# A change to a kernel

A Trainium2 kernel in raw Bass. Each change is traced through the code before it is run; then its result is given, and at the end why.

## The kernel

This version passes the check below. Parts that the changes do not touch are left out, as marked.

~~~python
from contextlib import ExitStack
import numpy as np
import concourse.bass as bass
from concourse import mybir
F32 = mybir.dt.float32
BF16 = mybir.dt.bfloat16
ALU = mybir.AluOpType
ACT = mybir.ActivationFunctionType
AX = mybir.AxisListType
P = 128
B, L, D = 8, 512, 256
KD = D // P
TT = L // P
NH, DH = 16, 64
QT = NH // 2
QW = NH * DH
SCALE = 8.0
NEG = float(-np.finfo(np.float32).max)
MASKED = -1.0e30
BIAS_W = L + P - 1
H2, CH, NC4 = 4, 32, 4
NCH = L // CH
E1, M1 = 8, 128
S1 = 256
E2, M2 = 16, 64
S2W = 512
G2 = 4
DELTA_PAD = 8
class Chain:
    def __init__(self, eng, sem):
        self.eng, self.sem, self.n = eng, sem, 0
    def __call__(self, ins):
        self.n += 1
        ins.then_inc(self.sem, 1)
        self.eng.wait_ge(self.sem, self.n)
def clear(nc, sems):
    def clear_part(eng, i):
        for s in sems[i::5]:
            eng.sem_clear(s)
    with nc.Block() as block:
        @block.sync
        def _(sp):
            clear_part(sp, 0)
        @block.tensor
        def _(pe):
            clear_part(pe, 1)
        @block.scalar
        def _(act):
            clear_part(act, 2)
        @block.vector
        def _(dve):
            clear_part(dve, 3)
        @block.gpsimd
        def _(pool):
            clear_part(pool, 4)
def space(nc, ctx, prefix):
    sems = []
    def sb(name, shape, dt=F32):
        return ctx.enter_context(nc.sbuf_tensor(f"{prefix}_{name}", shape, dt))
    def bank(name, dt=F32):
        return ctx.enter_context(nc.psum_tensor(f"{prefix}_{name}", [P, 2048 // (2 if dt == BF16 else 4)], dt))
    def sem(name):
        s = ctx.enter_context(nc.semaphore(f"{prefix}_{name}"))
        sems.append(s)
        return s
    return sb, bank, sem, sems
def row(ap, n):
    return bass.AP(tensor=ap.tensor, offset=ap.offset, ap=[[0, P], [1, n]])
def delta_inputs(nc, ctx, a, sem):
    def sb(name, shape):
        return ctx.enter_context(nc.sbuf_tensor(f"d_{name}", shape, F32))
    NG = 2 * H2 + 1
    F32R = mybir.dt.float32r
    w_high = ctx.enter_context(nc.sbuf_tensor("d_wqkv_high", [P, KD, 3 * D], F32R))
    with nc.sbuf_tensor("d_wqkv", [P, KD, 3 * D], F32) as wqkv:
        pass
    w_low = ctx.enter_context(nc.sbuf_tensor("d_wqkv_low", [P, KD, 3 * D], F32R))
# ... lines 78 to 81 left out
         "side": sb("side", [P, 2, P]), "eye16": sb("eye16", [P, CH // 2, CH // 2]), "corner": sb("corner", [P, CH]),
# ... lines 83 to 97 left out
def mixture_inputs(nc, ctx, a, sem):
    def sb(name, shape):
        return ctx.enter_context(nc.sbuf_tensor(f"m_{name}", shape, F32))
    t = {"routers": sb("routers", [P, KD, E1 + E2]), "wg": sb("wg", [DH, E1]), "cond": sb("cond", [DH, B]),
         "x_turn": sb("x_turn", [P, TT, D])}
    loads = [(t["routers"][:, :, 0:E1], a["L0_cond2_wt"]), (t["routers"][:, :, E1:], a["L0_ffn_router_w"]),
             (t["wg"][:], a["L0_cond2_wg"]), (t["cond"][:], a["c_cond"])]
    t["in"], t["x_in"], t["loads"] = sem("mixture_in"), sem("mixture_x_in"), loads
    return t
def attention_phase(nc, a, ident, delta, mixture, hT_out, bias_rows, hT_dram, inv_dram, weight_rows):
    QK_LAG, PV_LAG, S_SLOTS, PT_SLOTS = 2, 4, 5, 4
    BM_SLOTS, BM_LEAD = 6, 5
    NT = B * TT
    F32R = mybir.dt.float32r
    with ExitStack() as ctx:
        sb, bank, sem, sems = space(nc, ctx, "a")
        turn = sb("turn", [P, P])
        QKVN = QW + 2 * DH + NH
# ... lines 116 to 152 left out
        with ExitStack() as over:
            def mlp(name, shape):
                return over.enter_context(nc.sbuf_tensor(f"r_{name}", shape, F32))
# ... lines 156 to 169 left out
        S = sb("S", [P, S_SLOTS, L])
        PT = sb("PT", [P, PT_SLOTS, L])
# ... lines 172 to 182 left out
        LATE = slice(2 * NH, 2 * NH + NH // 2)
# ... lines 184 to 190 left out
        SB = [bank(f"S{i}") for i in range(2)]
        TB = [bank(f"T{i}") for i in range(2)]
        OB = [bank(f"O{i}") for i in range(2)]
        FB = [bank(f"F{i}") for i in range(2)]
# ... lines 195 to 201 left out
        N_MLP, N_MLP_REST, N_NULL, N_REST = 3, 6, 4, 9
        rows_out = sem("rows_out")
        NARROW = 4
# ... lines 205 to 224 left out
        SLOTS = {"stat": -28, "xn": -21, "xT": -17, "q0": -16, "q1": -16, "kv": -14, "ss": -13, "qn": -11, "kT": -8,
# ... lines 226 to 228 left out
        LATER = {"PE": {}, "DVE": {"qT2": 3, "qT0": 1, "scale1": -1, "weigh1": -1, "diff1": 1, "scale0": 1, "weigh0":
                 1}, "ACT": {"qT3": 2, "diff1": 1, "qT1": -1, "xT": -1, "hT": 1, "qs1": 1}, "POOL": {"ostat": -2,
                 "qs0": -2, "stat": 3, "qn": -1, "ss": 1}, "SP": {}}
        BACK = ("diff0", "weigh0", "wT0", "diff1", "scale0", "weigh1", "pnT", "scale1", "outp", "ostat", "hn", "hT")
# ... lines 233 to 249 left out
        FILLS = {"xT": 1, "q0": 1, "q1": 0, "kv": 0, "qT0": 0, "qT1": 0, "qT2": 0, "qT3": 1, "kT": 0, "pnT": 1,
                 "outp": 1, "hT": 0, "wT0": 0, "nullo": 0, "wide0": 0, "wide1": 1}
        filling, before, held = {}, {}, [[], []]
# ... lines 253 to 257 left out
        def drained(name, t, n):
            return {"xT": [(s["xnT_low"], t + 1)], "q0": [(s["q_ready"], 2 * t + 1)],
                    "q1": [(s["q_ready"], 2 * t + 2)], "kv": [(s["kv_ready"], 3 * t + 3), (s["sq_ready"], 3 * t + 3)],
                    "qT0": [(s["qT_act"], 2 * t + 1)], "qT1": [(s["qT_dve"], 2 * t + 1)],
                    "qT2": [(s["qT_act"], 2 * t + 2)], "qT3": [(s["qT_dve"], 2 * t + 2)],
                    "kT": [(s["kT_read"], t + 1)],
                    "wT0": [(s["weightT_ready"], t + 1)],
                    "pnT": [(s["pnrT_ready"], t + 1)], "outp": [(s["hn_ready"], t + 1)],
                    "hT": [(s["hT_ready"], t + 1)], "nullo": [(s["null_out_ready"], 1)],
                    "wide0": [(s["wide0_ready"], t + 1)], "wide1": [(s["wide1_ready"], t + 1)]}[name]
        DVE_HEADS = {5, 13, 15}
        def evac_by_dve(n):
            return n % NH in DVE_HEADS
        def count_dve(n):
            return n // NH * len(DVE_HEADS) + sum(h <= n % NH for h in DVE_HEADS)
        def width(n):
            return P * (n // NH % TT + 1)
        OWN, NULL = slice(0, QW + 2 * DH), slice(QW + 2 * DH, QKVN)
        W_NARROW = L - P
        null_flat = o[:].rearrange("p a d -> p (a d)")
        null_cols = null_flat.rearrange("p (k n) -> p k n", n=P)
        def toeplitz(i, cols):
            n = NH // NARROW
            return bass.AP(tensor=bias_rows.tensor, offset=i * n * (BIAS_W + 1) + cols.start,
                           ap=[[1, P], [BIAS_W + 1, n], [1, cols.stop - cols.start]])
        def load_bias(eng, i, cols, landed):
            n = NH // NARROW
            eng.dma_start(bias[:, i * n:(i + 1) * n, cols], toeplitz(i, cols)).then_inc(landed[i], 16)
        N_SPLITS = 6
        def split_part(n):
            return (slice(None), n // 3, slice(n % 3 * D, (n % 3 + 1) * D))
        NARROW_COLS, WIDE_COLS = slice(W_NARROW, L), slice(0, W_NARROW)
        with nc.Block() as block:
            @block.sync
            def _(sp):
                def load_x(t):
                    b, i = divmod(t, TT)
                    sp.dma_start(x[:, i], a["x"][b, i * P:(i + 1) * P, :]).then_inc(x_in[i], 16)
                def load_mask(b):
                    sp.dma_start(mask_in[b % 2][:], row(a["mask"][b, :], L)).then_inc(mask_loaded[b % 2], 16)
# ... lines 298 to 358 left out
            def wait_evac(eng, n):
                if evac_by_dve(n):
                    eng.wait_ge(s["probsT_dve"], count_dve(n))
                else:
                    eng.wait_ge(s["probsT_act"], n + 1 - count_dve(n))
            @block.tensor
            def _(pe):
                def unread(n, o=OB[1]):
                    words = ident[:].bitcast(BF16)
                    for _ in range(n):
                        pe.matmul(o[:, :].rearrange("p (a n) -> p a n", a=2), words[:, 0:P],
                                  words.unsqueeze(1).broadcast_to([P, 2, 2 * P]), start=True, stop=True)
                def fill(name, t, n=None):
                    n = FILLS[name] if n is None else n
                    if before[name, t]:
                        step, tile = before[name, t]
                        for sm, value in drained(step, tile, n):
                            pe.wait_ge(sm, value)
                    return FB[n]
# ... lines 378 to 526 left out
            def _(dve):
                link = Chain(dve, dve_chain)
                def filled(name, t):
                    dve.wait_ge(full[FILLS[name]], filling[name, t])
                    return FB[FILLS[name]]
# ... lines 532 to 546 left out
                def scale(t, i):
                    dve.wait_ge(weight_in[i], 32 * (t + 1))
                    dve.wait_ge(s["pv_done"], NH // 2 * t + 4 * (i + 1))
                    if t > 0:
                        dve.wait_ge(full[FILLS["outp"]], filling["outp", t - 1])
                    dve.tensor_tensor(oT[:, 4 * i:4 * i + 4].rearrange("p a n -> p (a n)"), OB[i][:, :], weight[:, i],
                                      ALU.mult).then_inc(s["o_scaled"], 1)
                link(dve.memset(rows[:, L:], NEG))
                for name, t in order("DVE"):
                    if name == "mlp":
# ... lines 557 to 571 left out
                        link(last)
                        dve.tensor_scalar(h_ve[:], h_mv[:, :, 1], 1e-5, None, ALU.add).then_inc(s["mlp_var"], 1)
                    elif name == "gain":
                        if t == 0:
# ... lines 576 to 590 left out
                    elif name == "nullk":
                        dve.wait_ge(null_in, 16 * N_NULL)
                        link(dve.tensor_tensor(sq[:, 0], nullk[:], nullk[:], ALU.mult))
                        link(dve.tensor_reduce(nulln[:, 0:1], sq[:, 0], AX.X, ALU.add))
                        dve.tensor_scalar(nulln[:, 0:1], nulln[:, 0:1], 1e-24, None, ALU.max).then_inc(s["null_sum"], 1)
                        dve.wait_ge(s["null_norm"], 1)
                        link(dve.tensor_scalar(nullk[:], nullk[:], nulln[:, 1:2], SCALE, ALU.mult, ALU.mult))
# ... lines 598 to 639 left out
                    elif name == "stat":
# ... lines 641 to 644 left out
                        link(dve.bn_aggr(mv[:], stats[:]))
                        dve.tensor_scalar(ve[:], mv[:, 1:2], 1e-5, None, ALU.add).then_inc(s["x_var"], 1)
                    elif name == "xn":
                        dve.wait_ge(s["x_rstd"], t + 1)
# ... lines 649 to 659 left out
                    elif name == "ss":
# ... lines 661 to 663 left out
                        link(dve.tensor_reduce(ss[:], sq[:], AX.X, ALU.add))
                        dve.tensor_scalar(ss[:], ss[:], 1e-24, None, ALU.max).then_inc(s["ss_ready"], 1)
                    elif name in ("qT1", "qT3"):
                        f = filled(name, t)
# ... lines 668 to 670 left out
                    elif name == "kT":
# ... lines 672 to 677 left out
                        if t > 0:
                            dve.wait_ge(s["kT_ready"], t)
                        dve.tensor_scalar(kf[:], f[:, 0:P], kscale[:, 2:3], None, ALU.mult).then_inc(s["kT_read"], 1)
                        dve.wait_ge(s["kT_read"], t + 1)
                        link(dve.tensor_copy(high, kf[:]))
# ... lines 683 to 706 left out
                    elif name == "ostat":
# ... lines 708 to 711 left out
                        link(dve.bn_aggr(mv2[:], stats2[:]))
                        dve.tensor_scalar(ve2[:], mv2[:, 1:2], 1e-5, None, ALU.add).then_inc(s["out_var"], 1)
                    elif name == "hn":
                        dve.wait_ge(s["out_rstd"], t + 1)
# ... lines 716 to 726 left out
                def filled(name, t):
                    act.wait_ge(full[FILLS[name]], filling[name, t])
                    return FB[FILLS[name]]
# ... lines 730 to 940 left out
def rank_below(dve, link, out, vals, lower, gt, ge, n_rows, n, k):
    other = vals.unsqueeze(2).broadcast_to([P, n_rows, n, n])
    own = vals.unsqueeze(3).broadcast_to([P, n_rows, n, n])
    g = gt[:, 0:n_rows * n * n].rearrange("p (r e f) -> p r e f", e=n, f=n)
    q = ge[:, 0:n_rows * n * n].rearrange("p (r e f) -> p r e f", e=n, f=n)
    dve.tensor_tensor(g, other, own, ALU.is_gt)
    link(dve.tensor_tensor(q, other, own, ALU.is_ge))
    link(dve.tensor_tensor(q, q, lower[:, 0:n, 0:n].unsqueeze(1).broadcast_to([P, n_rows, n, n]), ALU.mult))
    link(dve.tensor_tensor(g, g, q, ALU.max))
    link(dve.tensor_reduce(out, g, AX.X, ALU.add))
    link(dve.tensor_scalar(out, out, float(k), None, ALU.is_lt))
def mixtures_phase(nc, a, ident, mixture, kept_sems, x1_out, x1_dram, w_dram, out):
    F32R = mybir.dt.float32r
    with ExitStack() as ctx:
        sb, bank, sem, sems = space(nc, ctx, "m")
# ... lines 956 to 958 left out
        NI = (N1, N2)
        NE = (E1, E2)
        SHARED = (N1S, N2S)
        router_w = [[sb(f"router{m}{j}", [P, KD, P], F32R) for j in range(2)] for m in range(2)]
        def split_in_place(name, shape):
            high = sb(f"{name}_high", shape, F32R)
            with nc.sbuf_tensor(f"m_{name}_given", shape, F32) as given:
                pass
            return high, sb(f"{name}_low", shape, F32R), given
# ... lines 968 to 972 left out
        GB = [bank(f"G{i}") for i in range(2)]
        UB = [bank(f"U{i}") for i in range(2)]
        YB = [bank(f"Y{i}") for i in range(2)]
        MB = bank("M")
        N_LATE = 2
# ... lines 978 to 985 left out
        CUTS = ((0, 2, 6, N1), (0, 4, 8, N2))
# ... lines 987 to 1011 left out
        NU = len(units)
        w_in = [[[sem(f"w{m}{part}{s}_in") for s in range(2)] for part in range(3)] for m in range(2)]
        w_high = sem("w_high")
        w_low_dve = sem("w_low_dve")
        w_low_pool = sem("w_low_pool")
        BY_DVE = 10
        def split_done(eng, m, part, s):
            last = max(u for u in range(NU) if units[u][:3] == (m, part, s))
            if last < BY_DVE:
                eng.wait_ge(w_low_dve, last + 1)
            else:
                eng.wait_ge(w_low_pool, last + 1 - BY_DVE)
        G_SLOTS, H_SLOTS = 3, 2
        in0 = [sb(f"in0{j}", [P, KD, L], F32R) for j in range(2)]
        in1 = [[sb(f"in1{s}{j}", [P, KD, L], F32R) for j in range(2)] for s in range(2)]
        lgT = sb("lgT", [E2, L])
        lg = sb("lg", [P, TT, E1])
        mx = sb("mx", [P, TT])
        ex = sb("ex", [P, TT, E2])
        sc = sb("sc", [P, TT, E2])
        sbias = sb("sbias", [P, TT, E2])
        sel = sb("sel", [P, TT, E2])
        gsum = sb("gsum", [P, TT, G2])
        gsel = sb("gsel", [P, TT, G2])
        goff = sb("goff", [P, TT, G2])
        wsum = sb("wsum", [P, TT])
        w = sb("w", [P, TT, E2])
        rest = sb("rest", [P, TT, E2])
        wT = [sb(f"wT{i}", [E2, L]) for i in range(2)]
        W_SLOTS = 4
        spread = sb("spread", [P, W_SLOTS, L])
        gt = sb("gt", [P, TT * E1 * E1])
        ge = sb("ge", [P, TT * E1 * E1])
        hid = sb("hid", [P, G_SLOTS, L])
        hid_part = [sb(f"hid_part{j}", [P, H_SLOTS, L], F32R) for j in range(2)]
        outT = sb("outT", [P, KD, L])
        res = sb("res", [P, TT, D])
        x_ahead = mixture["x_in"]
        res_in = [sem(f"res_in{i}") for i in range(2)]
        res_out = [sem(f"res_out{i}") for i in range(2)]
        turned = sem("turned")
# ... lines 1053 to 1060 left out
        wT_psum = sem("wT_psum")
        wT_ready = sem("wT_ready")
        gate_psum = sem("gate_psum")
        up_psum = sem("up_psum")
        wT_out = sem("wT_out")
        spread_in = [sem(f"spread{i}_in") for i in range(W_SLOTS)]
        gate_active = sem("gate_active")
# ... lines 1068 to 1076 left out
        GROUPS = [(0, 0)]
# ... lines 1078 to 1080 left out
        NG = len(GROUPS)
        FIRST = [sum(NI[m] for m, _ in GROUPS[:g]) for g in range(NG + 1)]
        ITEMS = [(g, m, b, i) for g, (m, b) in enumerate(GROUPS) for i in range(NI[m])]
        NQ = len(ITEMS)
        AT = {mb: g for g, mb in enumerate(GROUPS)}
        FIRST_IN = [in1[1] if b == 1 else in0 for b in range(B)]
        TERMS = [(i, j, k) for k in range(KD) for i, j in ((0, 0), (0, 1), (1, 0))]
        SIDE, PARTS, W_AT = {}, {}, {}
        def side(q, *steps):
            SIDE.setdefault(q, []).extend(steps)
        def route_from(g, q):
            m = GROUPS[g][0]
            for n, part in enumerate(("spread", "choose", "weigh") if m == 0 else
                                     ("scores", "groups", "choose0", "choose1", "choose2", "choose3", "weigh")):
                PARTS.setdefault(q + n, []).append((part, g))
        side(-1, ("turn", 0, 0), ("turn", 0, 1), *[("split", u) for u in range(5)], ("logits", 0), ("rows", 0))
        SPLIT_AT = {0: range(5, 10), 3: range(10, 12), 4: range(12, 15)}
        SPLIT_AT.update({5 + n: range(15 + n, 16 + n) for n in range(NU - 15)})
        assert max(SPLIT_AT) < 2 * N1
        PARTS[-1] = [(part, 0) for part in ("spread", "choose", "weigh")]
        for g, (m, b) in enumerate(GROUPS):
            q0 = FIRST[g]
            W_AT[g] = q0 + (0 if g < 2 else 2 if g in (2, NG - 1) else -1)
            side(W_AT[g], ("weights", g))
            if g == 0:
                side(q0 + 3, ("turn", 1, 0))
                side(q0 + 4, ("turn", 1, 1))
                side(q0 + 5, ("logits", 1))
                side(q0 + 6, ("rows", 1))
                route_from(1, q0 + 6)
            elif m == 0 and b == 1:
                side(q0 + 2, ("logits", g + 1))
                side(q0 + 3, ("rows", g + 1))
                for n, part in ((3, "scores"), (5, "groups"), (6, "choose0"), (8, "choose1"), (9, "choose2"),
                                (10, "choose3"), (11, "weigh")):
                    PARTS.setdefault(q0 + n, []).append((part, g + 1))
            elif m == 0:
                side(q0 + 4, ("back", b - 2, 0))
                side(q0 + 5, ("back", b - 2, 1))
            elif b < B - 2:
                side(q0 + 2, ("turn", b + 2, 0))
                side(q0 + 3, ("turn", b + 2, 1))
                side(q0 + 4, ("logits", g + 1))
                side(q0 + 5, ("rows", g + 1))
                route_from(g + 1, q0 + 6)
                side(q0 + 8, ("logits", g + 2))
                side(q0 + 9, ("rows", g + 2))
                for n, part in ((10, "scores"), (11, "groups"), (13, "choose0"), (15, "choose1"), (17, "choose2"),
                                (19, "choose3"), (20, "weigh")):
                    PARTS.setdefault(q0 + n, []).append((part, g + 2))
            elif b == B - 2:
                side(q0 + 4, ("logits", g + 1))
                side(q0 + 5, ("rows", g + 1))
                route_from(g + 1, q0 + 6)
            else:
                side(q0 + 4, ("back", b - 1, 0))
                side(q0 + 5, ("back", b - 1, 1))
        side(NQ + 2, ("back", B - 1, 0), ("back", B - 1, 1))
        for q, us in SPLIT_AT.items():
            side(q, *[("split", u) for u in us])
        QS = range(-1, NQ + 3)
        FILLS = [s for q in QS for s in SIDE.get(q, ()) if s[0] != "split"]
        def nth(step):
            same = [s for s in FILLS if s[0] == step[0]]
            return same.index(step) + 1
        def n_exps(g):
            return [s[1] for s in FILLS if s[0] == "rows"].index(g) + 1
        def n_shifted(g):
            return sum(GROUPS[s[1]][0] == 0 for s in FILLS[:FILLS.index(("rows", g)) + 1] if s[0] == "rows")
        def m_bank_free(eng, step):
            n = FILLS.index(step)
            if n == 0:
                return
            last = FILLS[n - 1]
            if last[0] == "turn":
                eng.wait_ge(in0_low, nth(last))
            elif last[0] == "logits":
                eng.wait_ge(lgT_ready, nth(last))
            elif last[0] == "rows" and GROUPS[last[1]][0] == 0:
# ... lines 1160 to 1162 left out
            elif last[0] == "weights":
                eng.wait_ge(wT_ready, nth(last))
            else:
                eng.wait_ge(res_ready, nth(last))
        def routed(q):
            g, m, b, i = ITEMS[q]
            return i >= SHARED[m]
        def n_routed(q):
            return sum(routed(j) for j in range(q + 1))
        W_LOADS = {}
        for q in range(NQ):
            if routed(q):
                W_LOADS.setdefault(max(q - W_SLOTS + 1, W_AT[ITEMS[q][0]] + 1), []).append(q)
        assert all(at < qs[0] for at, qs in W_LOADS.items())
        def n_spread(q):
            return sum(1 + ITEMS[j][1] for j in range(q + 1) if routed(j) and (n_routed(q) - n_routed(j)) % W_SLOTS == 0)
        def n_y_act(g):
            return sum((KD, 1)[m] for m, _ in GROUPS[:g + 1])
        def taken_at(q):
            return FIRST.index(q - 1) - 1 if q - 1 in FIRST[1:] else None
        with nc.Block() as block:
            @block.sync
            def _(sp):
                def rows_of(dram, b, half_of):
                    return dram[b, half_of * 2 * P:(half_of + 1) * 2 * P, :].rearrange("(t p) d -> p t d", p=P)
                def load_turn(b):
                    sp.wait_ge(turned, 2 * b)
                    sp.dma_start(x_turn[:], x1_dram[b].rearrange("(t p) d -> p t d", p=P)).then_inc(x_ahead, 16)
                for u, (m, part, s, _, src, dst) in enumerate(units):
                    if u == NU // 2:
                        load_turn(1)
                    sp.dma_start(dst, src).then_inc(w_in[m][part][s], 16)
                sp.wait_ge(x1_out, 16 * B)
                for half_of in range(2):
                    sp.dma_start(res[:, 2 * half_of:2 * half_of + 2], rows_of(x1_dram, 0, half_of))\
                      .then_inc(res_in[half_of], 16)
                load_turn(2)
                for b in range(B):
                    if b + 3 < B:
                        load_turn(b + 3)
                    for half_of in range(2):
                        sp.wait_ge(res_ready, 2 * b + half_of + 1)
                        sp.dma_start(rows_of(out, b, half_of), res[:, 2 * half_of:2 * half_of + 2])\
                          .then_inc(res_out[half_of], 16)
                    for half_of in range(2):
                        sp.wait_ge(res_out[half_of], 16 * (b + 1))
                        if b + 1 < B:
                            sp.dma_start(res[:, 2 * half_of:2 * half_of + 2], rows_of(x1_dram, b + 1, half_of))\
                              .then_inc(res_in[half_of], 16)
            @block.tensor
            def _(pe):
                def unread(n):
                    rows = ident[:].bitcast(BF16)
                    for _ in range(n):
                        pe.matmul(YB[1][:, :].rearrange("p (a n) -> p a n", a=2), rows[:, 0:P],
                                  rows.unsqueeze(1).broadcast_to([P, 2, 2 * P]), start=True, stop=True)
                def turn(b, k):
                    if (b, k) == (0, 1):
                        unread(5)
                    pe.wait_ge(x_ahead, 16 * (b + 1))
                    m_bank_free(pe, ("turn", b, k))
                    for t in range(TT):
                        last = pe.transpose(MB[:, t * P:(t + 1) * P], x_turn[:, t, k * P:(k + 1) * P], ident[:])
                    last.then_inc(turned, 1)
                def logits(g):
                    m, b = GROUPS[g]
                    x = in1[b % 2] if m else FIRST_IN[b]
# ... lines 1230 to 1244 left out
                def rows(g):
                    n = NE[GROUPS[g][0]]
                    if g == 0:
                        unread(2)
                    pe.wait_ge(lgT_ready, nth(("logits", g)))
                    for t in range(TT):
                        last = pe.transpose(MB[:, t * n:(t + 1) * n], lgT[0:n, t * P:(t + 1) * P], ident[0:n, 0:n])
                    last.then_inc(rows_psum, 1)
                def weights_turned(g):
                    n = NE[GROUPS[g][0]]
                    pe.wait_ge(w_ready, nth(("weights", g)))
                    m_bank_free(pe, ("weights", g))
                    for t in range(TT):
                        last = pe.transpose(MB[0:n, t * P:(t + 1) * P], w[:, t, 0:n], ident[:])
                    last.then_inc(wT_psum, 1)
                def back(b, half_of):
                    pe.wait_ge(y_act, n_y_act(AT[1, b]))
                    pe.wait_ge(y_dve, n_y_act(AT[1, b]))
                    m_bank_free(pe, ("back", b, half_of))
                    for tt in range(2):
                        t = 2 * half_of + tt
                        for k in range(KD):
                            last = pe.transpose(MB[:, tt * D + k * P:tt * D + (k + 1) * P],
                                                outT[:, k, t * P:(t + 1) * P], ident[:])
                    last.then_inc(rows_back, 1)
                def project(q):
# ... lines 1271 to 1278 left out
                    if b == 0 and item in CUTS[m]:
                        split_done(pe, m, CUTS[m].index(item), 0)
                    if q >= 2:
                        pe.wait_ge(gate_active, q - 1)
                    for dst, wts, psum in ((GB, gate, gate_psum), (UB, up, up_psum)):
# ... lines 1284 to 1288 left out
                        last.then_inc(psum, 1)
                def project_down(q):
                    g, m, b, item = ITEMS[q]
                    pe.wait_ge(hid_high, q + 1)
                    pe.wait_ge(hid_low, q + 1)
                    if b == 0 and item in CUTS[m]:
                        split_done(pe, m, CUTS[m].index(item), 1)
                    if item == 0 and g > 0:
                        pe.wait_ge(y_act, n_y_act(g - 1))
                        pe.wait_ge(y_dve, n_y_act(g - 1))
                    for k in range(KD):
                        for i, j in ((0, 0), (0, 1), (1, 0)):
                            last = pe.matmul(YB[k][:, :], down[m][j][:, item, k * P:(k + 1) * P],
                                             hid_part[i][:, q % H_SLOTS], start=item == 0 and i + j == 0,
                                             stop=item == NI[m] - 1 and i == 1)
                    last.then_inc(hid_used, 1)
                pe.wait_ge(*loaded)
                pe.matmul(YB[0][0:E1, 0:B], wg[:], cond[:], start=True, stop=True).then_inc(cond_psum, 1)
                for q in QS:
                    if 0 <= q < NQ:
                        project(q)
                    for step in SIDE.get(q, ()):
                        if step[0] == "split":
                            continue
                        if step[0] == "turn":
                            turn(*step[1:])
                        elif step[0] == "logits":
                            logits(step[1])
                        elif step[0] == "rows":
                            rows(step[1])
                        elif step[0] == "weights":
                            weights_turned(step[1])
                        else:
                            back(*step[1:])
                    if 0 <= q - 2 < NQ:
                        project_down(q - 2)
            @block.scalar
            def _(act):
                def high(q):
                    if routed(q):
                        act.wait_ge(weighted, n_routed(q))
                    else:
                        act.wait_ge(mult_up, q + 1)
                    if q >= H_SLOTS:
                        act.wait_ge(hid_used, q - H_SLOTS + 1)
                    act.copy(hid_part[0][:, q % H_SLOTS], hid[:, q % G_SLOTS]).then_inc(hid_high, 1)
                late = [(lower[:], a["c_lower"]), (cb[:], row(a["L0_ffn_correction_bias"], E2))]
                assert len(late) == N_LATE
                for dst, src in late:
                    act.dma_start(dst, src).then_inc(loaded_late, 16)
                for q in QS:
                    if 0 <= q < NQ:
                        act.wait_ge(gate_psum, q + 1)
                        if q >= G_SLOTS:
                            act.wait_ge(hid_low, q - G_SLOTS + 1)
                        act.activation(hid[:, q % G_SLOTS], GB[q % 2][:, :],
                                       (ACT.Copy, ACT.Silu)[ITEMS[q][1]]).then_inc(gate_active, 1)
                    for step in SIDE.get(q, ()):
# ... lines 1347 to 1350 left out
                        elif step[0] == "turn":
                            act.wait_ge(turned, nth(step))
                            act.copy(FIRST_IN[step[1]][0][:, step[2]], MB[:, :]).then_inc(in0_high, 1)
                        elif step[0] == "logits":
                            m, b = GROUPS[step[1]]
                            act.wait_ge(logits_psum, nth(step))
                            if m == 0:
                                act.activation(lgT[0:E1, :], MB[0:E1, :], ACT.Identity, scale=0.5,
                                               bias=condg[:, b:b + 1]).then_inc(lgT_ready, 1)
                            else:
                                act.copy(lgT[:, :], MB[0:E2, :]).then_inc(lgT_ready, 1)
                        elif step[0] == "rows":
                            m, b = GROUPS[step[1]]
# ... lines 1364 to 1367 left out
                                act.activation(ex[:, :, 0:E1], lg[:], ACT.Exp).then_inc(exps_ready, 1)
                            else:
                                act.wait_ge(rows_psum, nth(step))
                                act.activation(ex[:], MB[:, 0:TT * E2].rearrange("p (t e) -> p t e", e=E2), ACT.Exp,
                                               scale=-1.0).then_inc(exps_ready, 1)
                    if 0 <= q - 1 < NQ:
                        high(q - 1)
                    for step in SIDE.get(q, ()):
                        if step[0] == "weights":
                            g = step[1]
                            n = NE[GROUPS[g][0]]
                            act.wait_ge(wT_ready, nth(step))
                            act.dma_start(w_dram[g % 2, 0:n], wT[g % 2][0:n]).then_inc(wT_out, 16)
                    for at in W_LOADS.get(q, ()):
                        g, m, b, item = ITEMS[at]
                        slot = (n_routed(at) - 1) % W_SLOTS
                        act.wait_ge(wT_out, 16 * nth(("weights", g)))
                        if n_routed(at) > W_SLOTS:
                            act.wait_ge(weighted, n_routed(at) - W_SLOTS)
                        for e in range(1 + m):
                            part = slice(e * M2, e * M2 + M2) if m else slice(0, P)
                            one = w_dram[g % 2, (1 + m) * (item - SHARED[m]) + e, :]
                            act.dma_start(spread[part, slot], bass.AP(tensor=one.tensor, offset=one.offset,
                                                                      ap=[[0, part.stop - part.start], [1, L]]))\
                               .then_inc(spread_in[slot], 16)
                    g = taken_at(q)
                    if g is not None:
                        m, b = GROUPS[g]
                        act.wait_ge(hid_used, FIRST[g + 1])
                        if m == 0:
                            for k in range(KD):
# ... lines 1399 to 1404 left out
            def _(pool):
                for m in range(2):
                    for j in range(2):
                        pool.memset(router_w[m][j][:].bitcast(F32), 0.0).then_inc(zeroed, 1)
                for q in range(NQ):
                    for u in SPLIT_AT.get(q, ()):
                        if u >= BY_DVE:
                            high_w, low_w, given_w = units[u][3]
                            pool.wait_ge(w_high, u + 1)
                            pool.tensor_tensor(low_w, given_w, high_w.bitcast(F32), ALU.subtract)\
                                .then_inc(w_low_pool, 1)
                    pool.wait_ge(hid_high, q + 1)
                    if q >= H_SLOTS:
                        pool.wait_ge(hid_used, q - H_SLOTS + 1)
                    pool.tensor_tensor(hid_part[1][:, q % H_SLOTS], hid[:, q % G_SLOTS],
                                       hid_part[0][:, q % H_SLOTS].bitcast(F32), ALU.subtract).then_inc(hid_low, 1)
            @block.vector
            def _(dve):
                link = Chain(dve, dve_chain)
                def spread_rows(v, n):
                    return v.unsqueeze(2).broadcast_to([P, TT, n])
                def in_groups(v):
                    return v.rearrange("p t (g e) -> p (t g) e", g=G2)
                def of_group(v):
                    return v.rearrange("p t g -> p (t g)").unsqueeze(2).broadcast_to([P, TT * G2, E2 // G2])
                def route(part, g):
                    m = GROUPS[g][0]
# ... lines 1432 to 1465 left out
                def weigh(q):
                    h = hid[:, q % G_SLOTS]
                    dve.wait_ge(mult_up, q + 1)
                    slot = (n_routed(q) - 1) % W_SLOTS
                    dve.wait_ge(spread_in[slot], 16 * n_spread(q))
                    dve.tensor_tensor(h, h, spread[:, slot], ALU.mult).then_inc(weighted, 1)
                dve.wait_ge(*loaded)
                dve.wait_ge(zeroed, 4)
                for m, cols in ((0, slice(0, E1)), (1, slice(E1, E1 + E2))):
                    n = NE[m]
                    dve.tensor_copy(router_w[m][0][:, :, 0:n], routers[:, :, cols]).then_inc(routers_high, 1)
# ... lines 1477 to 1480 left out
                dve.wait_ge(cond_psum, 1)
                link(dve.tensor_scalar(condg[:], YB[0][0:E1, 0:B], 0.5, None, ALU.mult))
                for q in QS:
                    if 0 <= q < NQ:
                        h = hid[:, q % G_SLOTS]
                        dve.wait_ge(gate_active, q + 1)
                        if ITEMS[q][1] == 0:
# ... lines 1488 to 1492 left out
                    for step in SIDE.get(q, ()):
# ... lines 1494 to 1498 left out
                        elif step[0] == "turn":
                            dve.wait_ge(in0_high, nth(step))
                            dve.tensor_tensor(FIRST_IN[step[1]][1][:, step[2]], MB[:, :], FIRST_IN[step[1]][0][:, step[2]].bitcast(F32),
                                              ALU.subtract).then_inc(in0_low, 1)
                        elif step[0] == "rows" and GROUPS[step[1]][0] == 0:
                            psum = MB[:, 0:TT * E1].rearrange("p (t e) -> p t e", e=E1)
                            dve.wait_ge(rows_psum, nth(step))
                            if n_exps(step[1]) > 1:
                                dve.wait_ge(exps_ready, n_exps(step[1]) - 1)
                            link(dve.tensor_reduce(mx[:], psum, AX.X, ALU.max))
                            dve.tensor_tensor(lg[:], psum, spread_rows(mx[:], E1), ALU.subtract).then_inc(shifted, 1)
                        elif step[0] == "weights":
                            g = step[1]
                            n = NE[GROUPS[g][0]]
                            dve.wait_ge(wT_psum, nth(step))
                            dve.tensor_copy(wT[g % 2][0:n], MB[0:n, :]).then_inc(wT_ready, 1)
                        elif step[0] == "back":
                            b, half_of = step[1:]
                            ts = slice(2 * half_of, 2 * half_of + 2)
                            dve.wait_ge(res_in[half_of], 16 * (b + 1))
                            dve.wait_ge(rows_back, nth(step))
                            r = res[:, ts].rearrange("p t d -> p (t d)")
                            dve.tensor_tensor(r, MB[:, :], r, ALU.add).then_inc(res_ready, 1)
                    g = taken_at(q)
                    if g is not None:
                        m, b = GROUPS[g]
                        if m == 0:
                            for k in range(KD):
# ... lines 1527 to 1529 left out
                        else:
                            dve.wait_ge(hid_used, FIRST[g + 1])
                            if b > 0:
                                dve.wait_ge(rows_back, 2 * b)
# ... lines 1534 to 1539 left out
def pieces(table):
    for r in range(-1, B + 3):
        for name, i, lag in table:
            if 0 <= r - lag < B and not (name == "fast" and r - lag < (B - 3 if i >= NCH - 4 else B - 2)) and not (name == "hold" and r - lag < B - 1):
                yield name, i, r - lag
def delta_phase(nc, a, ident, delta, mixture, hT_out, sem, x1_out, hT_dram, xg_dram, low_dram, inv_dram, x1_dram):
    PAD = DELTA_PAD
    NG = 2 * H2 + 1
    NX, IN, F, R, K = -1, 0, 1, 2, 3
    HALF = CH // 2
    with ExitStack() as ctx:
        sb, bank, _, _ = space(nc, ctx, "d")
        wsm, smb, conv, frac, cos, sin, rot, mixw, strict, causal, chunk_of, side, eye16, corner, wo, onw, x = (
            delta[n] for n in ("wsm", "smb", "conv", "frac", "cos", "sin", "rot", "mixw", "strict", "causal",
                               "chunk_of", "side", "eye16", "corner", "wo", "onw", "x"))
# ... lines 1555 to 1588 left out
        AT = sb("AT", [P, HALF, HALF])
# ... lines 1590 to 1592 left out
        Z = sb("Z", [P, TT, H2, CH])
# ... lines 1594 to 1600 left out
        MT = sb("MT", [P, NC4, TT, 2, DH])
        S = sb("S", [P, 4, 2, DH])
# ... lines 1603 to 1608 left out
        OB = [bank(f"O{i}") for i in range(2)]
        SB = bank("state")
        RING = [bank(f"R{i}") for i in range(5)]
# ... lines 1612 to 1692 left out
        NS = NCH - 1
        DENSER = {("M", 2): 1, ("M", 3): 2, ("M", 0): 1, ("Z", 0): 2, ("TZ", 0): 2}
        WARM = {("z", 0, 0): 12, ("proj", 0, 0): 6, ("qkT", 0, 0): 50, ("gram", 0, 1): 10, ("qkT", 1, 0): 16, ("qkT", 2, 0): 6, ("qkT", 3, 0): 3, ("gram", 0, 0): 9,
                ("z", 0, 1): 22, ("Z", 0, 0): 58, ("qkT", 0, 1): 8, ("qkT", 1, 1): 5}
        N_FAST = {**{(B - 1, i): 1 for i in range(NCH)}, **{(B - 2, i): 3 for i in range(NCH)},
                  **{(B - 3, i): 3 for i in range(NCH - 4, NCH)}}
        TERMS = [(j, s, k) for j, s in ((0, 0), (1, 0), (0, 1)) for k in range(KD)]
        PE_ROUND = [
# ... lines 1701 to 1716 left out
        ACT_ROUND = [
# ... lines 1718 to 1730 left out
        DVE_ROUND = [
# ... lines 1732 to 1746 left out
        POOL_ROUND = [
# ... lines 1748 to 1750 left out
        INV_STEPS = [range(1, 8), range(8, HALF - 1)]
        RINGED = {"fast", "hold", "proj", "gates", "mixer", "z", "v", "qkT", "gram", "attn", "uw", "gm", "qp", "M", "onT", "core", "Z", "TZ"}
        def drained(name, i, b):
            return {"fast": None, "hold": None, "proj": (proj_ready, 6 * b + i + 1), "gates": (gates_read, b + 1),
                    "mixer": (frac_sums, TT * b + i + 1), "z": (zm_ready, TT * b + i + 1),
                    "v": (vb_ready, 2 * b + i + 1), "qkT": (qkT_ready, TT * b + i + 1),
                    "gram": (low_ready, 2 * b + i + 1), "attn": (attn_ready, 4 * b + i + 1),
                    "uw": (uw_ready, TT * b + i + 1), "gm": (gm_ready, b + 1), "qp": (qp_ready, 2 * b + i + 1),
                    "M": (M_ready, 4 * b + [n for k, n, _ in ACT_ROUND if k == "M"].index(i) + 1 if name == "M" else 0),
                    "onT": (onT_ready, 2 * b + i + 1), "core": (x1_ready, 2 * b + i + 1),
                    "Z": (Z_ready, b + 1), "TZ": (inv_ready, b + 1)}[name]
        place, before = {}, {}
# ... lines 1763 to 1770 left out
        def M_count(b, c):
            return drained("M", c, b)[1]
        with nc.Block() as block:
            @block.sync
            def _(sp):
                for r_ in range(B + 3):
                    bi, bf, bk = r_, r_ - 1, r_ - 3
                    if bi < B - 1:
                        if bi > 0:
                            sp.wait_ge(mix_ready, KD * bi)
                            sp.wait_ge(proj_psum, 6 * bi)
                            sp.wait_ge(gates_psum, bi)
                        if bi == 0:
                            for i in range(TT):
                                sp.wait_ge(hT_out[i], 16 * B)
                        sp.dma_start(h[(bi + 1) % 2][:, :, PAD:], hT_dram[bi + 2]).then_inc(h_in[(bi + 1) % 2], 16)
                    if bi == B:
                        sp.wait_ge(x1_out, 16)
                        sp.dma_start(mixture["x_turn"][:], x1_dram[0].rearrange("(t p) d -> p t d", p=P))\
                          .then_inc(mixture["x_in"], 16)
                    if 0 <= bf < B:
                        sp.wait_ge(turned, bf + 1)
                        if bf > 1:
                            sp.wait_ge(inv_in, 16 * (bf - 1))
                        for s in range(2):
                            part, own_rows = slice(s * DH, (s + 1) * DH), slice(s * HALF, (s + 1) * HALF)
                            sp.dma_start(inv_dram[bf % 2, :, :, :, own_rows, own_rows].rearrange("t h c j i -> (t h c) j i"),
                                         AT[part]).then_inc(AT_out, 16)
                        sp.wait_ge(AT_out, 32 * (bf + 1))
                        if bf > 0:
                            sp.wait_ge(inv_ready, bf)
                        sp.dma_start(TT1[:].rearrange("p t h i -> p (t h) i"),
                                     inv_dram[bf % 2].rearrange("t h c j i -> (c j) (t h) i")).then_inc(inv_in, 16)
                    if 0 <= bk < B:
                        if bk > 0:
                            sp.wait_ge(x1_out, 16 * bk)
                        sp.wait_ge(xg_out, 16 * (bk + 1))
                        sp.dma_start(x1[:].rearrange("p t d -> p (t d)"), xg_dram[bk, :, :]).then_inc(xd_in, 16)
                    if 0 <= bk < B:
                        sp.wait_ge(x1_ready, 2 * (bk + 1))
                        sp.dma_start(x1_dram[bk].rearrange("(t p) d -> p t d", p=P), x1[:]).then_inc(x1_out, 16)
                    if bi < B:
                        sp.wait_ge(low_ready, 2 * (bi + 1))
                        sp.dma_start(low_dram[bi].rearrange("t h c i j -> (c i) (t h) j"),
                                     low[:].rearrange("p t h j -> p (t h) j")).then_inc(low_out, 16)
                        sp.wait_ge(low_out, 16 * (bi + 1))
                        if bi > 0:
                            sp.wait_ge(turned, bi)
                        for s in range(2):
                            part, own_rows = slice(s * DH, (s + 1) * DH), slice(s * HALF, (s + 1) * HALF)
                            sp.dma_start(A0[part], low_dram[bi, :, :, :, own_rows, own_rows].rearrange("t h c i j -> (t h c) i j"))\
                              .then_inc(A_in, 16)
                    if 0 <= bf < B:
                        sp.wait_ge(xg_ready, TT * (bf + 1))
                        sp.dma_start(xg_dram[bf, :, :], xg[:].rearrange("p t d -> p (t d)")).then_inc(xg_out, 16)
                        if bf + 1 < B:
                            sp.dma_start(x[:], a["x"][bf + 1].rearrange("(t p) d -> p t d", p=P)).then_inc(x_in, 16)
            @block.tensor
            def _(pe):
                def fill(name, i, b):
                    if before[name, i, b]:
                        pe.wait_ge(*before[name, i, b])
                    o = RING[place[name, i, b]]
                    unread(o, 2 if (name, b) == ("qkT", 2) else WARM.get((name, i, b), DENSER.get((name, i), 0)))
                    return o
                def unread(o, n, at=0):
                    rows = causal[:].bitcast(mybir.dt.bfloat16)
                    for _ in range(n):
                        pe.matmul(o[:, at:].rearrange("p (a n) -> p a n", a=2), rows[:, 0:P],
                                  rows[:, 0:(L - at) // 2].unsqueeze(1).broadcast_to([P, 2, (L - at) // 2]), start=True, stop=True)
# ... lines 1841 to 2046 left out
                def input_high(b):
                    if b == 0:
                        act.wait_ge(delta["h0_in"], 16)
                    else:
                        act.wait_ge(h_in[b % 2], 16 * ((b + 1) // 2))
                        act.wait_ge(proj_psum, 6 * b)
                    act.copy(h_part[0][:], h[b % 2][:, :, PAD:]).then_inc(h_high, 1)
# ... lines 2054 to 2153 left out
            def _(dve):
                link = Chain(dve, dve_chain)
                def input_low(b):
                    dve.wait_ge(h_high, b + 1)
                    dve.tensor_tensor(h_part[1][:], h[b % 2][:, :, PAD:], h_part[0][:].bitcast(F32),
                                      ALU.subtract).then_inc(h_low, 1)
# ... lines 2160 to 2164 left out
                link(dve.tensor_reduce(own[:], frac[:, :, :, 1], AX.X, ALU.add))
                dve.tensor_scalar(own[:], own[:], 2.0, None, ALU.add).then_inc(own_ready, 1)
                dve.wait_ge(rot_ready, 1)
                for t in range(TT):
# ... lines 2169 to 2174 left out
                for name, i, b in pieces(DVE_ROUND):
# ... lines 2176 to 2228 left out
                    elif name == "rss":
                        n = TT * b + i
                        dve.wait_ge(rsq_ready, n + 1)
                        link(dve.tensor_reduce(rss[:, i % 2], rsq[:], AX.X, ALU.add))
                        dve.tensor_scalar(rss[:, i % 2], rss[:, i % 2], 1e-6, None, ALU.add).then_inc(rss_ready, 1)
                    elif name == "qk":
                        n, j = TT * b + i, 1 + b % 3
# ... lines 2236 to 2418 left out
def bass_adaln(nc, a, out, scratch):
    with ExitStack() as ctx:
        _, _, sem, sems = space(nc, ctx, "s")
        ident = ctx.enter_context(nc.sbuf_tensor("s_ident", [P, P], F32))
        mixture = mixture_inputs(nc, ctx, a, sem)
        hT_out = [sem(f"hT_out{i}") for i in range(TT)]
        x1_out = sem("x1_out")
        with ExitStack() as until_delta:
            delta = delta_inputs(nc, until_delta, a, sem)
            attention_phase(nc, a, ident, delta, mixture, hT_out, scratch["bias_rows"], scratch["hT"], scratch["inv"],
                            scratch["weight_rows"])
            delta_phase(nc, a, ident, delta, mixture, hT_out, sem, x1_out, scratch["hT"], scratch["xg"], scratch["low"],
                        scratch["inv"], scratch["x1"])
        mixtures_phase(nc, a, ident, mixture, sems, x1_out, scratch["x1"], scratch["w"], out)
def kernel(**inputs):
# ... lines 2434 to 2461 left out
    side = _np.zeros((P, 2, P), _np.float32)
# ... lines 2463 to 2476 left out
    for n, v in arrays.items():
        a[n] = nc.dram_tensor(f"in_{n}", v.shape, _mybir.dt.from_np(v.dtype), kind="ExternalInput").ap()
        fed[f"in_{n}"] = v
    out = nc.dram_tensor("out", [B, L, D], _mybir.dt.float32, kind="ExternalOutput").ap()
# ... lines 2481 to 2484 left out
    scratch = {n: nc.dram_tensor(f"s_{n}", shape, _mybir.dt.float32, kind="Internal").ap() for n, shape in shapes.items()}
# ... lines 2486 to 2489 left out
~~~

## The check

Each version is built for the chip and then run in the instruction-level simulator with its race detector on. The run must end, and the outputs must be finite and agree with the reference within bounds. A version can fail by a data race, a semaphore race, a deadlock, NaN or inf, wrong values, a read of memory that it has not written, or a refusal by the build. The simulator fills memory that was never written with NaN and refuses most reads of bytes that still belong to an earlier tile.

## Change 1, to the kernel above

~~~diff
--- before.py
+++ after.py
@@ -1021,7 +1021,8 @@
                 eng.wait_ge(w_low_dve, last + 1)
             else:
                 eng.wait_ge(w_low_pool, last + 1 - BY_DVE)
-        G_SLOTS, H_SLOTS = 3, 2
+        G_SLOTS, H_SLOTS = 4, 3
+        DOWN_LAG = 3
         in0 = [sb(f"in0{j}", [P, KD, L], F32R) for j in range(2)]
         in1 = [[sb(f"in1{s}{j}", [P, KD, L], F32R) for j in range(2)] for s in range(2)]
         lgT = sb("lgT", [E2, L])
@@ -1109,9 +1110,9 @@
                 side(q0 + 6, ("rows", 1))
                 route_from(1, q0 + 6)
             elif m == 0 and b == 1:
-                side(q0 + 2, ("logits", g + 1))
-                side(q0 + 3, ("rows", g + 1))
-                for n, part in ((3, "scores"), (5, "groups"), (6, "choose0"), (8, "choose1"), (9, "choose2"),
+                side(q0 + 3, ("logits", g + 1))
+                side(q0 + 4, ("rows", g + 1))
+                for n, part in ((4, "scores"), (5, "groups"), (6, "choose0"), (8, "choose1"), (9, "choose2"),
                                 (10, "choose3"), (11, "weigh")):
                     PARTS.setdefault(q0 + n, []).append((part, g + 1))
             elif m == 0:
@@ -1135,10 +1136,10 @@
             else:
                 side(q0 + 4, ("back", b - 1, 0))
                 side(q0 + 5, ("back", b - 1, 1))
-        side(NQ + 2, ("back", B - 1, 0), ("back", B - 1, 1))
+        side(NQ + DOWN_LAG, ("back", B - 1, 0), ("back", B - 1, 1))
         for q, us in SPLIT_AT.items():
             side(q, *[("split", u) for u in us])
-        QS = range(-1, NQ + 3)
+        QS = range(-1, NQ + DOWN_LAG + 1)
         FILLS = [s for q in QS for s in SIDE.get(q, ()) if s[0] != "split"]
         def nth(step):
             same = [s for s in FILLS if s[0] == step[0]]
@@ -1179,7 +1180,8 @@
         def n_y_act(g):
             return sum((KD, 1)[m] for m, _ in GROUPS[:g + 1])
         def taken_at(q):
-            return FIRST.index(q - 1) - 1 if q - 1 in FIRST[1:] else None
+            first = q - DOWN_LAG + 1
+            return FIRST.index(first) - 1 if first in FIRST[1:] else None
         with nc.Block() as block:
             @block.sync
             def _(sp):
@@ -1320,8 +1322,8 @@
                             weights_turned(step[1])
                         else:
                             back(*step[1:])
-                    if 0 <= q - 2 < NQ:
-                        project_down(q - 2)
+                    if 0 <= q - DOWN_LAG < NQ:
+                        project_down(q - DOWN_LAG)
             @block.scalar
             def _(act):
                 def high(q):
~~~

### Trace

1. The hunks in order.
   - `G_SLOTS, H_SLOTS` go from 3, 2 to 4, 3, which grows `hid` and both `hid_part` tensors. `DOWN_LAG = 3` is new.
   - In the `m == 0 and b == 1` branch, `logits` moves to q0+3, `rows` to q0+4 and `scores` to q0+4.
   - The last `back` pair moves from NQ+2 to NQ+3, and `QS` ends at NQ+3.
   - `taken_at(q)` now tests `q - 2` in `FIRST[1:]`, where it tested `q - 1`.
   - `project_down(q - 2)` becomes `project_down(q - 3)`. It touches `YB`, `hid_used`, `hid_high` and `hid_low`.

2. Sizes of the loops. `one = w_dram[g % 2, (1 + m) * (item - SHARED[m]) + e, :]` must cover 8 rows for m=0 and 16 for m=1, so each mixture has 8 routed items. `S1 = 256` gives 2 shared items of 128 columns and `S2W = 512` gives 4. So N1 = 10 and N2 = 12, which agrees with `CUTS = ((0, 2, 6, N1), (0, 4, 8, N2))`. The lines that define N1 and N2 are left out. The group order is partly left out too; the branches imply (0,0), (0,1), (1,0), (0,2), (1,1), ..., (0,7), (1,6), (1,7).

3. `hid` slots. The activation at q writes `hid[:, q % 4]` after `act.wait_ge(hid_low, q - G_SLOTS + 1)`. At q=4 it waits for `hid_low` 1, which is Pool's read of item 0 from slot 0. That subtraction itself waited for `hid_high` 1, so ACT's read is over as well. At q=5 the value is 2 and the slot is 1. Both move together with the constant.

4. `hid_part` slots. `high(q)` waits for `hid_used` at q-2 from q=3 on, and Pool does the same. At q=3 slot 0 is rewritten after `project_down(0)`. Does that cycle? PE runs `project_down(0)` in its iteration 3, while ACT runs `high(3)` in iteration 4. `project_down(0)` needs `hid_high` 1 and `hid_low` 1, neither of which needs `hid_used`. At q=20, `high(20)` runs in ACT iteration 21 and needs `hid_used` 18, from `project_down(17)` in PE iteration 20. `project(21)` needs only `gate_active` 20 among its printed waits; the rest of `project` is left out. No cycle appears.

5. Group hand-over. For the first group, `FIRST[1]` = 10, so `taken_at(12)` returns 0. ACT waits there for `hid_used` 10, raised by `project_down(9)` in PE iteration 12, after that iteration's side steps. `project_down(10)` in iteration 13 has `item == 0` and waits for `y_act` and `y_dve` of group 0, and these can arrive. The `YB` banks are therefore drained before `start=True` overwrites them.

6. Does any side step on PE need a take of its own iteration? Logits of group 2, which is (1,0), read the `in1[0]` that the take at 12 produces. At the old q0+2 = 12, PE would have reached `logits` before `project_down(9)`. Now `logits` is at 13 and `rows` at 14. ACT completes its part in iteration 12, and the turns or weights of iteration 12 do not need that take. The body of `logits` is left out, but its producers now lie one iteration ahead.

7. The other `in1` readers. Logits of (1,b+1) come at q0+8 of group (1,b), and their producer (0,b+1) is taken at q0+2. Logits of (1,7) come at q0+4 of (1,6), with (0,7) taken at q0+2. Each leaves at least two iterations. The `back` steps are at q0+4, and the preceding (1,b) group is taken at q0+2.

8. The tail. NQ = 8*10 + 8*12 = 176. `project_down(175)` runs at 178, `taken_at(178)` matches FIRST = 176, and `back(7, ...)` runs at 179 = NQ+3. `QS = range(-1, 180)` includes it. ACT and DVE reach 178 before 179, so the wait for `y_act` in `back` can be met.

9. Reuse of `outT` and `in1`. DVE's take of (1,b) waits for `rows_back` 2*b, and `back(b-1)` lies in the intervening group, or at q0+4 of (1,7) for b=7. The take that overwrites `in1[b%2]` comes after `hid_used` has counted every item of its own group, so the older group's projections are over on PE's in-order matmuls.

10. Routing and the `MB` bank. `FILLS` around the move still has `logits` 2 directly followed by `rows` 2, since only splits can share iterations 13 and 14 and they are filtered out. `rows` waits for `lgT_ready` of exactly that step. `scores` at 14 keeps the iteration of `rows`, as 13 and 13 did before. `weigh` comes at 21 and `weights` of group 2 at 20+2 = 22. No count turns over.

11. Space, since slots grew. L fp32 values are 2048 bytes per partition. `hid` grows by 2048 and each of the two `hid_part` tensors by 2048, so 6144 bytes in all. Is that free? The weight allocation is left out, but its shapes follow from uses. One item has gate and up of KD*128*4 = 1024 bytes each and down of D*4 = 1024. With 22 items that is 67584 bytes, and high plus low (the given tensor lies in place of low) is 135168.

12. The remaining large tensors after the change are `in0` 8192, `in1` 16384, `lgT` 2048, `wT` 4096, `spread` 8192, `gt` and `ge` 2048, `hid` 8192, `hid_part` 12288, `outT` 4096, `res` 4096, `router_w` 4096 and `x_turn` 4096. They add up to 77824. With the weights that is 212992 bytes, exactly 208 KiB.

13. The small tensors come on top: `ident` 512, `routers` 192, `wg` and `cond` 64, `lg` 128, `ex`, `sc`, `sbias` and `sel` 1024, `w` and `rest` 512, then the group sums, `mx` and `wsum`, and `lower`, `cb` and `condg`, whose lines are left out. By a rough guess that is about 2912. On that guess the total is about 215904 after the change and about 209760 before it. The Trainium skill's SBUF page gives 224 KiB active less 16 KiB of DMA-descriptor scratch, about 208 KiB or 212992 bytes. The earlier version fits with about 3.2 KB to spare; the new one exceeds it by about 2.9 KB. Whether `kernel` shrinks that scratch is in lines left out.

14. Can lifetimes relieve this? `delta_inputs` tensors end with `until_delta`, so they are already outside the sum. `sb` in `mixtures_phase` enters every tensor into one `ctx` held to the end, and only the given tensors are released early. Nothing counted in steps 11 to 13 shares bytes with another.

15. Weighing. The schedule change is coherent: slots, waits, takes, logits and tail all move by one, and no race or cycle was found. The allocation is checked before any instruction runs, and by the inferred sizes the three extra slots overrun the usable partition. The forecast is that the build refuses for lack of SBUF space. The doubt is the unseen weight allocation and the scratch size; if the space is there, the closest access is the `hid_part` rewrite, closed by `act.wait_ge(hid_used, q - H_SLOTS + 1)`.

Verdict before the run: the build refuses it (chance of passing: 35 in 100).

### Result

The version was refused by the build.

~~~text
AssertionError: ran out of SBUF while allocating tensor m_res (dt.float32[128, 4, 256]); need 4096B, have 128B (base=229216, top=229344)
  line 2488, in kernel: bass_adaln(nc, a, out, scratch)
  line 2434, in bass_adaln: mixtures_phase(nc, a, ident, mixture, sems, x1_out, scratch["x1"], scratch["w"], out)
  line 1049, in mixtures_phase: res = sb("res", [P, TT, D])
  line 59, in sb: return ctx.enter_context(nc.sbuf_tensor(f"{prefix}_{name}", shape, dt))
~~~

## Trying a fix

Steps 12 and 13 found this overrun. At `m_res`, 4096 B are needed against 128 B between `base=229216` and `top=229344`, so 3968 B are missing. The three added 2048 B slots cause it. `lgT` and both `wT` fill only 16 partitions each; sharing one row range returns 4096 B and keeps every slot.

~~~diff
--- before.py
+++ after.py
@@ -1026,5 +1026,6 @@
         in0 = [sb(f"in0{j}", [P, KD, L], F32R) for j in range(2)]
         in1 = [[sb(f"in1{s}{j}", [P, KD, L], F32R) for j in range(2)] for s in range(2)]
-        lgT = sb("lgT", [E2, L])
+        turned_rows = sb("turned_rows", [64 + E2, L])
+        lgT = turned_rows[0:E2, :]
         lg = sb("lg", [P, TT, E1])
         mx = sb("mx", [P, TT])
@@ -1039,5 +1040,5 @@
         w = sb("w", [P, TT, E2])
         rest = sb("rest", [P, TT, E2])
-        wT = [sb(f"wT{i}", [E2, L]) for i in range(2)]
+        wT = [turned_rows[32 * (i + 1):32 * (i + 1) + E2, :] for i in range(2)]
         W_SLOTS = 4
         spread = sb("spread", [P, W_SLOTS, L])
~~~

Three 2048 B ranges become one, so `res` should start at 225120 and end at 229216, 128 B under the top. The partitions 0-15, 32-47 and 64-79 are disjoint, and the existing waits still order each part. Risks are a tensor allocated after `res` in left-out lines, a refusal of the copy from `MB` at partition 0 to partition 32 or 64, and a fault in the deeper schedule that the build error hid. Chance of passing: 80 in 100.

The patched version passed the check.

The run confirms that `res` and all that follows it now fit, and that the copies from `MB` into partitions 32 and 64 are accepted; it was not run on a chip. The patch cures the fault for the check by a real saving of space. It adds no wait and gives up no part of the change: both ring constants and `DOWN_LAG` stay. What it gives up is slack, as only 128 bytes remain above `res`. No other printed place needs mending.

## Why change 1 failed

The rule is the allocator's, as the message states it: each tensor must fit below the top. A tensor of few partitions still takes its bytes on all 128. Before the change no wait or order protected these lines, only a margin: with the base at 223072, `res` ended at 227168, which left 2176 bytes, and the growth is larger than that.

On a chip. The build refuses this version, so no program exists and nothing reaches a chip.

The trace in hindsight. The forecast was right, and by the right cause: steps 11 to 13 decided it. The growth of 6144, the large-tensor sum 77824 and the total 212992 recount correctly.

Step 13 is false in "exceeds it by about 2.9 KB": the message gives 3968 bytes through `res`. It is also false in "about 3.2 KB to spare": the earlier version had 2176 through `res`.

Its total of 215904 is 17408 below 233312, where `res` would have ended. A 16 KiB scratch below the tensors would explain all but 1024 of that, but no line printed shows it. The weight sizes and `lower`, `cb`, `condg` rested on left-out lines.

The refused build could not test the schedule findings of steps 3 to 10. The patched version keeps that schedule and all the added slots, and its pass agrees with them.

To carry over. When a change adds ring slots to on-chip tensors, multiply the added slots by the bytes of one slot per partition for each tensor that uses the constant, and compare the sum with the bytes left per partition.
